# A change to a kernel

A Trainium2 kernel in raw Bass. Each change is traced through the code before it is run; then its result is given, and at the end why.

## The inputs

From the reference program:

~~~python
kernel_name = 'mk_decoder_postln_d4_seqx_r8_4b12df'
~~~

The reference program's inputs, by name, type and shape:

~~~text
x: float32 [32, 128, 128]
ctx_768: float32 [32, 128, 96]
mask_BxS_bf1: bool [32, 128]
mask_BxS2_bf1: bool [32, 128]
L0_attn_Wq: float32 [128, 128]
L0_attn_bq: float32 [128]
L0_attn_Wk: float32 [128, 128]
L0_attn_bk: float32 [128]
L0_attn_Wv: float32 [128, 128]
L0_attn_bv: float32 [128]
L0_attn_Wp: float32 [128, 128]
L0_attn_bp: float32 [128]
L0_attn_bias_table: float32 [249, 16]
L0_attn_temperature: float32 [1]
L0_xattn_Wq: float32 [128, 128]
L0_xattn_Wk: float32 [96, 128]
L0_xattn_Wv: float32 [96, 128]
L0_xattn_W_film_in: float32 [128, 256]
L0_xattn_b_film_in: float32 [256]
L0_xattn_W_film_out: float32 [128, 256]
L0_xattn_b_film_out: float32 [256]
L0_xattn_g_norm_in: float32 [128]
L0_xattn_b_norm_in: float32 [128]
L0_xattn_g_norm_out: float32 [128]
L0_xattn_b_norm_out: float32 [128]
L0_xattn_g_ffn: float32 [128]
L0_xattn_b_ffn: float32 [128]
L0_xattn_W1: float32 [128, 512]
L0_xattn_b1: float32 [512]
L0_xattn_W2: float32 [512, 128]
L0_xattn_b2: float32 [128]
L0_xattn_log_dt: float32 [128]
L0_xattn_A_re: float32 [128, 64]
L0_xattn_A_im: float32 [128, 64]
L0_xattn_C_re: float32 [128, 64]
L0_xattn_C_im: float32 [128, 64]
L0_xattn_D_skip: float32 [128]
L0_xattn_mod_gate: float32 []
L0_ffn_slot_init: float32 [64, 128]
L0_ffn_slot_scale: float32 [64, 1]
L0_ffn_w1: float32 [64, 256]
L0_ffn_b1: float32 [64]
L0_ffn_w2: float32 [64, 64]
L0_ffn_b2: float32 [64]
L0_ffn_gru_wih: float32 [384, 128]
L0_ffn_gru_whh: float32 [384, 128]
L0_ffn_gru_bih: float32 [384]
L0_ffn_gru_bhh: float32 [384]
L0_ffn_wv: float32 [128, 128]
L0_ffn_bv: float32 [128]
L0_ffn_wo: float32 [128, 128]
L0_ffn_bo: float32 [128]
L0_ffn_tau: float32 [1]
L1_attn_Wq: float32 [128, 128]
L1_attn_bq: float32 [128]
L1_attn_Wk: float32 [128, 128]
L1_attn_bk: float32 [128]
L1_attn_Wv: float32 [128, 128]
L1_attn_bv: float32 [128]
L1_attn_Wo: float32 [128, 128]
L1_attn_bo: float32 [128]
L1_xattn_Wq: float32 [128, 512]
L1_xattn_Wk: float32 [96, 512]
L1_xattn_Wv: float32 [96, 512]
L1_xattn_Wout: float32 [512, 128]
L1_xattn_bout: float32 [128]
L1_ffn_ln1_w: float32 [128]
L1_ffn_ln2_w: float32 [128]
L1_ffn_Wq: float32 [128, 128]
L1_ffn_Wk: float32 [128, 32]
L1_ffn_Wv: float32 [128, 32]
L1_ffn_Wo: float32 [128, 128]
L1_ffn_Wr: float32 [128, 8]
L1_ffn_Wg: float32 [8, 128, 256]
L1_ffn_Wu: float32 [8, 128, 256]
L1_ffn_Wd: float32 [8, 256, 128]
L2_attn_Wq: float32 [128, 128]
L2_attn_bq: float32 [128]
L2_attn_Wk: float32 [128, 128]
L2_attn_bk: float32 [128]
L2_attn_Wv: float32 [128, 128]
L2_attn_bv: float32 [128]
L2_attn_Wo: float32 [128, 128]
L2_attn_bo: float32 [128]
L2_xattn_Wq: float32 [128, 128]
L2_xattn_bq: float32 [128]
L2_xattn_Wk: float32 [96, 128]
L2_xattn_bk: float32 [128]
L2_xattn_Wv: float32 [96, 128]
L2_xattn_bv: float32 [128]
L2_xattn_W1: float32 [128, 256]
L2_xattn_b1: float32 [256]
L2_xattn_W2: float32 [256, 128]
L2_xattn_b2: float32 [128]
L2_ffn_We: float32 [8, 128, 128]
L2_ffn_be: float32 [8, 128]
L2_ffn_Wg: float32 [8, 128]
L2_ffn_bg: float32 [8]
L3_attn_W_qkv: float32 [128, 3072]
L3_attn_W_out: float32 [1024, 128]
L3_xattn_Wq: float32 [128, 128]
L3_xattn_bq: float32 [128]
L3_xattn_Wk: float32 [96, 128]
L3_xattn_bk: float32 [128]
L3_xattn_Wv: float32 [96, 128]
L3_xattn_bv: float32 [128]
L3_xattn_Wo: float32 [128, 128]
L3_xattn_bo: float32 [128]
L3_ffn_gate_w: float32 [8, 128]
L3_ffn_gate_b: float32 [8]
L3_ffn_expert_w: float32 [8, 128, 128]
L3_ffn_expert_b: float32 [8, 128]
~~~

## The kernel

This version passes the check below. Parts that the changes do not touch are left out, as marked.

~~~python
from contextlib import ExitStack
import numpy as np
import concourse.bass as bass
from concourse import mybir
ALU = mybir.AluOpType
ACT = mybir.ActivationFunctionType
AX = mybir.AxisListType
F32 = mybir.dt.float32
BF16 = mybir.dt.bfloat16
U8 = mybir.dt.uint8
U32 = mybir.dt.uint32
I32 = mybir.dt.int32
P = 128
# ... lines 14 to 16 left out
STEPS = NB // 2
D64 = 64
NE = 8
NS = 64
D16 = 16
H16, D8 = 16, 8
# ... lines 23 to 29 left out
        self.sem, self.base, self.per = sem, base, per
    def at(self, step, n):
        return step * self.per + (self.base + n)
class Signals:
    def __init__(self, nc):
        self.nc, self.last, self.of = nc, {}, (0, "")
# ... lines 36 to 39 left out
        self.last, self.of = {}, (self.of[0] + 1, name)
# ... lines 41 to 46 left out
        self.last[name] = (c, steps)
        return c
    def pair(self, name, per=1, steps=STEPS):
        return [self.one(f"{name}{s}", per, steps) for s in range(2)]
    def ring(self, name, n, per, steps=STEPS):
# ... lines 52 to 56 left out
def head_mask():
# ... lines 58 to 61 left out
def host_pack(I):
    A = []
# ... lines 64 to 69 left out
    put("const", "iota8", rows(np.tile(np.arange(NE, dtype=np.float32), NB)))
# ... lines 71 to 82 left out
    bias = g(n + "bias_table")[rel]
# ... lines 84 to 212 left out
class Kernel:
    def __init__(self, nc, ctx, table, pack, x, ctxT, masks, out):
        self.nc, self.ctx = nc, ctx
        self.sig = Signals(nc)
        self.x, self.ctxT_dram, self.masks, self.out = x, ctxT, masks, out
        self.pack_dram = pack
        self.X = self.sb("X", [P, NB, DM], F32)
        self.ctxT = self.sb("ctxT", [DC, NB, P], F32)
        self.place, self.span, o = {}, {}, 0
        for stage, name, r, c in table:
# ... lines 223 to 231 left out
        self.bank = [ctx.enter_context(nc.psum_tensor(f"bank{i}", [P, 512], F32)) for i in range(8)]
# ... lines 233 to 238 left out
        self.loaded = {s: ctx.enter_context(nc.semaphore(f"weights_loaded{s}")) for s in self.span}
        self.x_loaded = ctx.enter_context(nc.semaphore("x_loaded"))
        self.ctx_loaded = ctx.enter_context(nc.semaphore("ctx_loaded"))
# ... lines 242 to 244 left out
    def sb(self, name, shape, dt):
        return self.ctx.enter_context(self.nc.sbuf_tensor(name, shape, dt))
    def w(self, name):
        stage, r, o, c = self.place[name]
        tile = self.consts if stage == "const" else self.weights[BUFFER[stage]]
        return tile[0:r, o:o + c]
    def load_weights(self, eng, stage):
        if stage in self.span:
            a, b = self.span[stage]
            tile = self.consts if stage == "const" else self.weights[BUFFER[stage]]
# ... lines 255 to 296 left out
def rms_root(k, pool, ms, s, t, mean_square, plus_eps, root):
# ... lines 298 to 300 left out
    k.nc.gpsimd.tensor_tensor(ms[:, s, 2:3], ms[:, s, 1:2], k.neg_half[:, 0:1],
                              ALU.pow).then_inc(root[s].sem, 1)
class Tail:
    def __init__(self, k, ctx, name, steps=STEPS):
        sig = k.sig
        self.k, self.nc = k, k.nc
        self.r = ctx.enter_context(k.nc.sbuf_tensor(name + "r", [P, 2, DM], F32))
        self.st = ctx.enter_context(k.nc.sbuf_tensor(name + "st", [P, 2, 6], F32))
        self.mv = ctx.enter_context(k.nc.sbuf_tensor(name + "mv", [P, 2, 2], F32))
        self.rs = ctx.enter_context(k.nc.sbuf_tensor(name + "rstd", [P, 2, 2], F32))
        self.summed = sig.pair("summed", 1, steps)
        self.halves = sig.pair("ln_halves", 1, steps)
        self.moments = sig.pair("ln_moments", 1, steps)
        self.var_eps = sig.pair("ln_var_eps", 1, steps)
        self.rstd_sb = sig.pair("ln_rstd", 1, steps)
        self.written = sig.pair("x_written", 1, steps)
    def stats(self, dve, t, s):
        nc = self.nc
        dve.wait_ge(self.summed[s].sem, self.summed[s].at(t, 1))
        nc.vector.bn_stats(self.st[:, s, :], self.r[:, s, :]).then_inc(self.halves[s].sem, 1)
        dve.wait_ge(self.halves[s].sem, self.halves[s].at(t, 1))
        nc.vector.tensor_copy(self.k.carry[:, 1:2], self.k.carry[:, 0:1])
        nc.vector.bn_aggr(self.mv[:, s, :], self.st[:, s, :]).then_inc(self.moments[s].sem, 1)
    def rstd(self, pool, t, s):
        nc = self.nc
        pool.wait_ge(self.moments[s].sem, self.moments[s].at(t, 1))
        nc.gpsimd.tensor_tensor(self.rs[:, s, 0:1], self.mv[:, s, 1:2], self.k.eps[:, 0:1],
                                ALU.add).then_inc(self.var_eps[s].sem, 1)
        pool.wait_ge(self.var_eps[s].sem, self.var_eps[s].at(t, 1))
        nc.gpsimd.tensor_tensor(self.rs[:, s, 1:2], self.rs[:, s, 0:1], self.k.neg_half[:, 0:1],
                                ALU.pow).then_inc(self.rstd_sb[s].sem, 1)
    def apply(self, dve, t, s):
        nc = self.nc
        dve.wait_ge(self.rstd_sb[s].sem, self.rstd_sb[s].at(t, 1))
        nc.vector.tensor_scalar(self.k.X[:, 2 * t + s, :], self.r[:, s, :], self.mv[:, s, 0:1],
                                self.rs[:, s, 1:2], ALU.subtract, ALU.mult).then_inc(self.written[s].sem, 1)
def attention8(k, stage, name, cross=False, bias=False, mlp=False, grouped=None, scale=D8 ** -0.5):
    k.sig.new_stage(name)
    nc, sig = k.nc, k.sig
    with ExitStack() as ctx:
        def sb(what, shape, dt=F32):
            return ctx.enter_context(nc.sbuf_tensor(f"{name}_{what}", shape, dt))
        xs = sb("xs", [P, 2, DM])
# ... lines 344 to 346 left out
        qT, kT = qk[:, :, 0, :], qk[:, :, 1, :]
        if grouped is not None:
            turned = sb("turned", [P, 2, 4, P])
            xn = sb("xn", [P, 2, DM])
            ms = sb("ms", [P, 2, 4])
            rms_in = sig.pair("rms_in")
            rms_eps = sig.pair("rms_eps")
            rms_rs = sig.pair("rms_rs")
            xn_sb = sig.pair("xn_sb")
            turned_sb = sig.pair("turned_sb")
        if mlp:
            hid = sb("hid", [P, 2, 2, P])
            hid_ps = sig.pair("hid_ps")
            hid_sb = sig.pair("hid_sb")
        qTm = sb("qTm", [P, 2, H16, P])
        q16 = sb("q16", [P, 2, P], BF16)
        k16m = sb("k16m", [P, 2, H16, P], BF16)
        if bias:
            bias16 = sb("bias16", [P, H16 * P], BF16)
        v1 = sb("v1", [P, 2, H16, D8 + 1])
        nm = sb("nm", [P, 2, H16], BF16)
        nmT = sb("nmT", [P, 2, P], BF16)
        pT = sb("pT", [P, 2, H16, P])
        rs = sb("rs", [P, 2, H16])
        o = sb("o", [P, 2, DM])
        oT = sb("oT", [P, 2, P])
        xb = sb("xb", [P, 2, DM])
        tail = Tail(k, ctx, name)
        r, r_sb, x_out = tail.r, tail.summed, tail.written
        sc = sb("sc", [P, 4])
        sq = sb("sq", [P, 2, DM]) if grouped is not None else None
        A, B, C, O = k.bank[0], k.bank[1], k.bank[2], k.bank[3]
        ring = k.bank[4:8]
        ident = k.w("ident")
        added = bias or grouped is not None
        src_x = xs if grouped is None else xn
        src_ready = staged = sig.pair("staged")
        if grouped is not None:
            src_ready = xn_sb
        xT_ps = sig.pair("xT_ps")
        xT_sb = sig.pair("xT_sb")
        qk_ps = sig.pair("qk_ps")
        v_ps = sig.pair("v_ps")
        q_sb = sig.pair("q_sb")
        k_sb = sig.pair("k_sb")
        v_sb = sig.pair("v_sb")
        qm_sb = sig.pair("qm_sb")
        km16_sb = sig.pair("km16_sb")
        bias16_sb = sig.one("bias16_sb", 1, 1)
        filled = sig.ring("scores_in_bank", 4, 4)
        max_read = sig.ring("max_read", 4, 2)
        nmT_ps = sig.pair("nmT_ps")
        nmT_sb = sig.pair("nmT_sb")
        p_sb = sig.pair("p_sb", 4)
        o_ps = sig.pair("o_ps")
        o_sb = sig.pair("o_sb")
        oT_ps = sig.pair("oT_ps")
# ... lines 404 to 410 stand in the diff
            def _(sp):
# ... lines 412 to 431 stand in the diff
                    for s in range(2):
                        if grouped is not None:
                            pool.wait_ge(turned_sb[s].sem, turned_sb[s].at(t, 1))
                            pool.wait_ge(p_sb[s].sem, p_sb[s].at(t, 0))
                            nc.gpsimd.tensor_tensor(qk[:, s], turned[:, s, 0:2, :], turned[:, s, 2:4, :],
                                                    ALU.add).then_inc(k_sb[s].sem, 1)
                        q_ready = q_sb if grouped is None else k_sb
                        pool.wait_ge(q_ready[s].sem, q_ready[s].at(t, 1))
                        pool.wait_ge(p_sb[s].sem, p_sb[s].at(t, 0))
                        nc.gpsimd.tensor_tensor(
# ... lines 442 to 478 stand in the diff
                                             ACT.Copy).then_inc(nmT_sb[s].sem, 1)
                        for j in range(4):
                            if j == 0:
                                act.wait_ge(o_ps[s].sem, o_ps[s].at(t, 0))
                            act.wait_ge(filled[j].sem, filled[j].at(t, 3 + s))
# ... lines 484 to 489 stand in the diff
                        if mlp:
                            act.wait_ge(hid_ps[s].sem, hid_ps[s].at(t, 1))
                            for c in range(2):
# ... lines 493 to 500 stand in the diff
                    nc.vector.tensor_scalar(sc[:, 0:1], k.w(name + "temp"), 0.1, 10.0, ALU.max,
                                            ALU.min).then_inc(const.sem, 1)
                    dve.wait_ge(const.sem, const.base + 2)
                    nc.vector.tensor_scalar(sc[:, 2:3], sc[:, 0:1], float(np.float32(np.sqrt(DM))), None,
# ... lines 505 to 603 stand in the diff
                        else:
                            pe.wait_ge(b_read[0].sem, b_read[0].at(t, 1))
                        src = cs[:, s, :] if cross else xT[:, s, :]
                        nc.tensor.matmul(B[:, 0:P], k.w(name + "Wq"), xT[:, s, :], start=True, stop=True)
                        if grouped is not None:
                            nc.tensor.matmul(B[:, 2 * P:3 * P], k.w(name + "Wq_swapped"), src, start=True, stop=True)
# ... lines 610 to 621 stand in the diff
                            if s == 0:
                                pe.wait_ge(p_sb[1].sem, p_sb[1].at(t, 0))
                            else:
                                pe.wait_ge(max_read[j].sem, max_read[j].at(t, 1))
                            if bias:
                                nc.tensor.matmul(ring[j][:], k.ident_bf[:], bias16[:, 512 * j:512 * j + 512],
                                                 start=True, stop=False)
                            if grouped is not None:
                                nc.tensor.matmul(ring[j][:], k.ident_bf[:], k.causal[:, 0].rearrange("p h q -> p (h q)"),
                                                 start=True, stop=False)
                            nc.tensor.matmul(ring[j][:], q16[:, s, :],
                                             k16m[:, s, 4 * j:4 * j + 4, :].rearrange("p h q -> p (h q)"),
                                             start=not added, stop=True).then_inc(filled[j].sem, 1)
                    for s in range(2):
# ... lines 636 to 641 stand in the diff
                        pe.wait_ge(qm_sb[s].sem, qm_sb[s].at(t, 1))
                        for j in range(4):
                            if s == 0:
                                pe.wait_ge(max_read[j].sem, max_read[j].at(t, 2))
                            else:
                                pe.wait_ge(p_sb[0].sem, p_sb[0].at(t, j + 1))
                            if bias:
                                nc.tensor.matmul(ring[j][:], ident, k.w(name + "bias_kq")[:, 512 * j:512 * j + 512],
                                                 start=True, stop=False, skip_group_check=True)
                            if grouped is not None:
                                nc.tensor.matmul(ring[j][:], k.ident_bf[:], k.causal[:, 1].rearrange("p h q -> p (h q)"),
                                                 start=True, stop=False, skip_group_check=True)
                            nc.tensor.matmul(ring[j][:], kT[:, s, :],
                                             qTm[:, s, 4 * j:4 * j + 4, :].rearrange("p h q -> p (h q)"),
                                             start=not added, stop=False, skip_group_check=True)
                            for i in range(4):
# ... lines 658 to 663 stand in the diff
                        if s == 0:
                            pe.wait_ge(o_sb[1].sem, o_sb[1].at(t, 0))
                        else:
                            pe.wait_ge(o_sb[0].sem, o_sb[0].at(t, 1))
                        for h in range(H16):
# ... lines 669 to 699 stand in the diff
    C2 = heads // 2
    UN = heads // 4
    VN = heads * D64 // 512
    W1 = D64 + 1
    QK = 2 * C2 if rope else C2
    ANY = QK + 2 * VN + 2
    with ExitStack() as ctx:
        def sb(what, shape, dt=F32):
            return ctx.enter_context(nc.sbuf_tensor(f"{name}_{what}", shape, dt))
        xs = sb("xs", [P, 2, DM])
        cs = sb("cs", [DC, 2, P])
        xT = sb("xT", [P, 2, P])
        qk = sb("qk", [P, 2, C2, 2, P])
        qk16 = sb("qk16", [P, 2, C2, 2, P], BF16) if rope else qk
        turned = sb("turned", [P, 2, 2, 2 * P]) if rope else None
        v1 = sb("v1", [P, 2, heads, W1])
        nm = sb("nm", [P, 2, P], BF16)
        nmT = sb("nmT", [P, 2, P], BF16)
        pT = sb("pT", [P, heads, P])
        rs = sb("rs", [P, 4])
        o = sb("o", [P, heads, D64])
        oT = sb("oT", [P, C2, P])
        xb = sb("xb", [P, 2, DM])
        tail = Tail(k, ctx, name)
        A, proj, O = k.bank[0], k.bank[1:3], k.bank[3]
        ring = k.bank[4:8]
        ident = k.w("ident")
        src = cs if cross else xT
        staged = sig.pair("staged")
        xT_ps = sig.pair("xT_ps")
        xT_sb = sig.pair("xT_sb")
        proj_ps = sig.ring("proj_ps", 2, ANY // 2)
        proj_read = sig.ring("proj_read", 2, (ANY - 2 - (QK if rope else 0)) // 2)
        turned_sb = sig.one("turned_units", QK, STEPS)
        qk_sb = sig.one("qk_units", QK, STEPS)
        qk16_sb = sig.one("qk16_sb", 2, STEPS)
        filled = sig.ring("scores_in_bank", UN, 4)
        max_read = sig.ring("max_read", UN, 2)
        nm_sb = sig.pair("nm_both")
        nmT_ps = sig.pair("nmT_ps")
        nmT_sb = sig.pair("nmT_sb")
        p_sb = sig.pair("p_sb", UN)
        o_ps = sig.pair("o_units_ps", UN)
        rs_sb = sig.pair("rs_units", UN)
        o_sb = sig.pair("o_units", UN)
        oT_ps = sig.pair("oT_banks_ps", C2 // 4)
        oT_sb = sig.pair("oT_banks", C2 // 4)
        xb_sb = sig.pair("xb_sb")
        const = sig.one("stage_const", 1, 1)
        def unit_heads(j):
            return [8 * (j // 2) + 2 * i + j % 2 for i in range(4)]
        with nc.Block() as block:
# ... lines 752 to 755 left out
            def _(pool):
                nc.gpsimd.memset(nm[:], 0.0)
                nc.gpsimd.memset(v1[:], 1.0).then_inc(const.sem, 1)
                pool.wait_ge(k.loaded[stage], 16)
                pool.wait_ge(k.ctx_loaded, 16)
                with pool.Fori(0, STEPS) as t:
                    for s in range(2):
                        pool.wait_ge(xT_ps[s].sem, xT_ps[s].at(t, 0))
                        if cross:
                            pool.wait_ge(nmT_ps[s].sem, nmT_ps[s].at(t, 0))
                            nc.gpsimd.tensor_copy(cs[:, s, :], k.ctxT[:, 2 * t + s, :])
                        if rope:
                            pool.wait_ge(tail.summed[s].sem, tail.summed[s].at(t, 0))
                        nc.gpsimd.tensor_copy(xs[:, s, :], k.X[:, 2 * t + s, :]).then_inc(staged[s].sem, 1)
                    for u in range(QK if rope else 0):
                        if u == 0:
                            pool.wait_ge(p_sb[1].sem, p_sb[1].at(t, 0))
                        pool.wait_ge(turned_sb.sem, turned_sb.at(t, u + 1))
                        nc.gpsimd.tensor_tensor(qk[:, u // C2, u % C2].rearrange("p s q -> p (s q)"),
                                                turned[:, u % 2, 0, :], turned[:, u % 2, 1, :],
                                                ALU.add).then_inc(qk_sb.sem, 1)
                    for s in range(2):
                        if not rope:
                            pool.wait_ge(tail.summed[s].sem, tail.summed[s].at(t, 0))
                            pool.wait_ge(staged[s].sem, staged[s].at(t, 1))
                            nc.gpsimd.tensor_tensor(xb[:, s, :], xs[:, s, :], k.w(name + "bo"),
                                                    ALU.add).then_inc(xb_sb[s].sem, 1)
# ... lines 783 to 785 left out
            def _(act):
                act.wait_ge(k.loaded[stage], 16)
                act.wait_ge(const.sem, const.base + 1)
                with act.Fori(0, STEPS) as t:
                    for s in range(2):
                        act.wait_ge(xT_ps[s].sem, xT_ps[s].at(t, 1))
                        nc.scalar.activation(xT[:, s, :], A[:, 0:P], ACT.Copy).then_inc(xT_sb[s].sem, 1)
                    for u in range(0 if rope else QK):
                        act.wait_ge(proj_ps[u % 2].sem, proj_ps[u % 2].at(t, u // 2 + 1))
                        nc.scalar.activation(qk[:, u // (C2 // 2), 2 * (u % (C2 // 2)):2 * (u % (C2 // 2)) + 2]
                                             .rearrange("p c s q -> p (c s q)"), proj[u % 2][:],
                                             ACT.Copy).then_inc(proj_read[u % 2].sem, 1)
                    for s in range(2):
                        act.wait_ge(o_ps[s].sem, o_ps[s].at(t, 0))
                        for i in range(VN):
                            u = QK + VN * s + i
                            act.wait_ge(proj_ps[u % 2].sem, proj_ps[u % 2].at(t, u // 2 + 1))
                            nc.scalar.activation(v1[:, s, 8 * i:8 * i + 8, 0:D64],
# ... lines 804 to 822 left out
            def _(dve):
                dve.wait_ge(k.loaded[stage], 16)
                dve.wait_ge(const.sem, const.base + 1)
                with dve.Fori(0, STEPS) as t:
# ... lines 827 to 848 left out
                    for s in range(2):
                        for j in range(UN):
                            dve.wait_ge(o_ps[s].sem, o_ps[s].at(t, j + 1))
                            ov = O[:, 0:4 * W1].rearrange("p (h d) -> p h d", d=W1)
# ... lines 853 to 918 left out
                            nc.tensor.matmul(proj[u % 2][:], src[:, s, :], k.w(name + "Wv")[:, 512 * i:512 * i + 512],
                                             start=True, stop=True).then_inc(proj_ps[u % 2].sem, 1)
# ... lines 921 to 997 left out
def attention_relu(k, stage, name):
    k.sig.new_stage(name)
    nc, sig = k.nc, k.sig
    with ExitStack() as ctx:
        def sb(what, shape, dt=F32):
            return ctx.enter_context(nc.sbuf_tensor(f"{name}_{what}", shape, dt))
        xs = sb("xs", [P, 2, DM])
        xb = sb("xb", [P, 2, DM])
        xT = sb("xT", [P, 2, P])
        qT = sb("qT", [P, 2, P])
# ... lines 1008 to 1011 left out
        tail = Tail(k, ctx, name)
        bank = lambda s, i: k.bank[4 * s + i]
        staged = sig.pair("staged")
        xT_ps, xT_sb = sig.pair("xT_ps"), sig.pair("xT_sb")
        q_ps, q_sb = sig.pair("q_ps"), sig.pair("q_sb")
# ... lines 1017 to 1019 left out
        y_ps, xb_sb = sig.pair("y_ps"), sig.pair("xb_sb")
        with nc.Block() as block:
# ... lines 1022 to 1034 left out
                        nc.gpsimd.tensor_tensor(xb[:, s, :], xs[:, s, :], k.w(name + "bo"),
                                                ALU.add).then_inc(xb_sb[s].sem, 1)
# ... lines 1037 to 1039 left out
            def _(act):
                act.wait_ge(k.loaded[stage], 16)
                with act.Fori(0, STEPS) as t:
# ... lines 1043 to 1045 left out
                    for s in range(2):
                        act.wait_ge(q_ps[s].sem, q_ps[s].at(t, 1))
                        nc.scalar.activation(qT[:, s, :], bank(s, 1)[:, 0:P], ACT.Relu,
                                             bias=k.w(name + "bq")).then_inc(q_sb[s].sem, 1)
# ... lines 1050 to 1103 left out
                        nc.tensor.matmul(bank(s, 3)[:, 0:DM], aT[:, s, :], k.w(name + "Wo"), start=True,
                                         stop=True).then_inc(y_ps[s].sem, 1)
def attention_linear(k, stage, name):
    k.sig.new_stage(name)
    nc, sig = k.nc, k.sig
    with ExitStack() as ctx:
        def sb(what, shape, dt=F32):
            return ctx.enter_context(nc.sbuf_tensor(f"{name}_{what}", shape, dt))
        HT = sb("HT", [P, NB, P])
        xs = sb("xs", [P, 2, DM])
        staged = sig.pair("staged")
        xT_ps, xT_sb = sig.pair("xT_ps"), sig.pair("xT_sb")
        with nc.Block() as block:
# ... lines 1117 to 1123 left out
            def _(act):
                act.wait_ge(k.loaded[stage], 16)
                with act.Fori(0, STEPS) as t:
                    for s in range(2):
                        act.wait_ge(xT_ps[s].sem, xT_ps[s].at(t, 1))
                        nc.scalar.activation(HT[:, 2 * t + s, :], k.bank[s][:, 0:P], ACT.Identity,
                                             bias=k.w("positions")[:, bass.ds(2 * t + s, 1)]).then_inc(xT_sb[s].sem, 1)
# ... lines 1131 to 1142 left out
        v1 = sb("v1", [P, 2, 2, DM])
# ... lines 1144 to 1147 left out
        k_sb, v_sb, q_sb = sig.pair("k_sb"), sig.pair("v_sb"), sig.pair("q_sb")
# ... lines 1149 to 1152 left out
        y_ps, y_sb = sig.pair("y_ps"), sig.pair("y_sb")
# ... lines 1154 to 1177 left out
                                             bias=k.w(name + "bo")).then_inc(y_sb[s].sem, 1)
# ... lines 1179 to 1245 left out
                        nc.tensor.matmul(k.bank[2 * s][:, 0:P], k.w(name + "Wo"), att[:, s, :], start=True,
                                         stop=True).then_inc(y_ps[s].sem, 1)
        tail = Tail(k, ctx, name)
# ... lines 1249 to 1280 left out
def film_conv(k, stage, name):
    nc, sig = k.nc, k.sig
# ... lines 1283 to 1289 left out
    with ExitStack() as outer:
        def keep(what, shape, dt=F32):
            return outer.enter_context(nc.sbuf_tensor(f"{name}_{what}", shape, dt))
# ... lines 1293 to 1296 left out
        with ExitStack() as mid:
            def hold(what, shape, dt=F32):
                return mid.enter_context(nc.sbuf_tensor(f"{name}_{what}", shape, dt))
# ... lines 1300 to 1302 left out
            with ExitStack() as ctx:
                def sb(what, shape, dt=F32):
                    return ctx.enter_context(nc.sbuf_tensor(f"{name}_{what}", shape, dt))
# ... lines 1306 to 1349 left out
                        def link(ins):
                            n[0] += 1
                            ins.then_inc(step.sem, 1)
                            dve.wait_ge(step.sem, n[0])
# ... lines 1354 to 1428 left out
                xs = sb("xs", [P, 2, DM])
                cx = sb("cx", [DC, 2, P])
                xb = sb("xb", [P, 2, DM])
                gate = sb("gate_now", [P, 2, 1])
                xT, qT = sb("xT", [P, 2, P]), sb("qT", [P, 2, P])
                kT = sb("kT", [P, 2, heads, P])
                v = sb("v", [P, 2, DM])
                sc = sb("sc", [P, 2, heads, P])
# ... lines 1437 to 1660 left out
                                nc.tensor.matmul(bank(s, 3)[:, 2 * P:3 * P], cx[:, s, :], k.w(name + "Wv"),
                                                 start=True, stop=True).then_inc(v_ps[s].sem, 1)
# ... lines 1663 to 1878 left out
    nc, sig = k.nc, k.sig
# ... lines 1880 to 1894 left out
        A, B = k.bank[0], k.bank[1]
# ... lines 1896 to 1899 left out
                def link(ins):
                    n[0] += 1
                    ins.then_inc(step.sem, 1)
                    dve.wait_ge(step.sem, step.base + n[0])
# ... lines 1904 to 1934 left out
        xs = sb("xs", [P, 2, DM])
        xT = sb("xT", [P, 2, P])
        hT = sb("hT", [NS, 2, P])
        bank = lambda s, i: k.bank[4 * s + i]
        staged = sig.pair("staged")
        xT_ps, xT_sb = sig.pair("xT_ps"), sig.pair("xT_sb")
        hid_ps, hid_sb = sig.pair("hid_ps"), sig.pair("hid_sb")
# ... lines 1942 to 2003 left out
        oT = sb("oT", [P, 2, P])
        xb = sb("xb", [P, 2, DM])
        tail = Tail(k, ctx, name)
        staged, xb_sb = sig.pair("staged"), sig.pair("xb_sb")
# ... lines 2008 to 2015 left out
        sv_ps, sv_sb, oT_ps, oT_sb, y_ps = (sig.pair(n) for n in ("sv_ps", "sv_sb", "oT_ps", "oT_sb", "y_ps"))
# ... lines 2017 to 2034 left out
                        nc.gpsimd.tensor_tensor(xb[:, s, :], x1[:, s, 0:DM], k.w(name + "bo"),
                                                ALU.add).then_inc(xb_sb[s].sem, 1)
# ... lines 2037 to 2115 left out
                        nc.vector.tensor_tensor(sv[:, s, :], bank(s, 3)[0:NS, 0:DM], k.w(name + "bv"),
                                                ALU.add).then_inc(sv_sb[s].sem, 1)
# ... lines 2118 to 2164 left out
    nc, sig = k.nc, k.sig
# ... lines 2166 to 2168 left out
        xs = sb("xs", [P, 2, DM])
        xn = sb("xn", [P, 2, DM])
        sq = sb("sq", [P, 2, DM])
        ms = sb("ms", [P, 2, 4])
        xT = sb("xT", [P, 2, P])
        staged = sig.pair("staged")
        rms_in, rms_eps, rms_rs = sig.pair("rms_in"), sig.pair("rms_eps"), sig.pair("rms_rs")
        xn_sb = sig.pair("xn_sb")
        xT_ps, xT_sb = sig.pair("xT_ps"), sig.pair("xT_sb", 2)
# ... lines 2178 to 2180 left out
        bank = lambda s, i: k.bank[4 * s + i]
# ... lines 2182 to 2237 left out
    nc, sig = k.nc, k.sig
# ... lines 2239 to 2258 left out
                def link(ins):
                    n[0] += 1
                    ins.then_inc(step.sem, 1)
                    dve.wait_ge(step.sem, step.base + n[0])
# ... lines 2263 to 2290 left out
    nc, sig = k.nc, k.sig
# ... lines 2292 to 2300 left out
        tail = Tail(k, ctx, name + "e_")
# ... lines 2302 to 2306 left out
        y_ps = sig.one("experts_ps", NE, STEPS)
# ... lines 2308 to 2391 left out
    nc, sig = k.nc, k.sig
# ... lines 2393 to 2401 left out
        xb = sb("xb", [P, 2, DM])
        tail = Tail(k, ctx, name)
        bank = lambda s, i: k.bank[4 * s + i]
        staged = sig.pair("staged")
        wT_ps, wT_sb = sig.pair("wT_ps"), sig.pair("wT_sb")
        bias_ps, xb_sb = sig.pair("bias_ps"), sig.pair("xb_sb")
        y_ps = sig.pair("y_ps")
# ... lines 2409 to 2472 left out
    nc, sig = k.nc, k.sig
# ... lines 2474 to 2476 left out
        xs = sb("xs", [P, 2, DM])
# ... lines 2478 to 2488 left out
        xT_ps, xT_sb = sig.pair("xT_ps"), sig.pair("xT_sb")
# ... lines 2490 to 2511 left out
                def link(ins):
                    n[0] += 1
                    ins.then_inc(step.sem, 1)
                    dve.wait_ge(step.sem, step.base + n[0])
# ... lines 2516 to 2551 left out
    nc, sig = k.nc, k.sig
# ... lines 2553 to 2557 left out
        tail = Tail(k, ctx, name)
# ... lines 2559 to 2563 left out
        y_ps = sig.pair("y_ps")
# ... lines 2565 to 2688 left out
~~~

## The check

Each version is built for the chip and then run in the instruction-level simulator with its race detector on. The run must end, and the outputs must be finite and agree with the reference within bounds. A version can fail by a data race, a semaphore race, a deadlock, NaN or inf, wrong values, a read of memory that it has not written, or a refusal by the build. The simulator fills memory that was never written with NaN and refuses most reads of bytes that still belong to an earlier tile.

## Change 1, to the kernel above

~~~diff
--- before.py
+++ after.py
@@ -404,7 +404,7 @@
         oT_sb = sig.pair("oT_sb")
         y_ps = sig.pair("y_ps")
         xb_sb = sig.pair("xb_sb")
-        dve_step = sig.pair("dve_step", 1)
+        rs_sb = sig.pair("rs_sb")
         const = sig.one("stage_const", 4, 1)
         with nc.Block() as block:
             @block.sync
@@ -412,20 +412,14 @@
                 k.load_weights(sp, k.next_stage(stage))
             @block.gpsimd
             def _(pool):
-                nc.gpsimd.memset(nmT[:], 0.0)
-                nc.gpsimd.memset(v1[:], 1.0).then_inc(const.sem, 1)
-                pool.wait_ge(k.loaded[stage], 16)
-                if cross:
-                    pool.wait_ge(k.ctx_loaded, 16)
-                with pool.Fori(0, STEPS) as t:
+                def stage_in(t):
                     for s in range(2):
                         pool.wait_ge(xT_ps[s].sem, xT_ps[s].at(t, 0))
-                        if grouped is not None:
-                            pool.wait_ge(x_out[s].sem, x_out[s].at(t, 0))
                         if cross:
                             pool.wait_ge(v_ps[s].sem, v_ps[s].at(t, 0))
                             nc.gpsimd.tensor_copy(cs[:, s, :], k.ctxT[:, 2 * t + s, :])
                         nc.gpsimd.tensor_copy(xs[:, s, :], k.X[:, 2 * t + s, :]).then_inc(staged[s].sem, 1)
+                def spread_queries(t):
                     for s in range(2):
                         if grouped is not None:
                             rms_root(k, pool, ms, s, t, rms_in, rms_eps, rms_rs)
@@ -442,37 +436,55 @@
                             qTm[:, s], qT[:, s, :].unsqueeze(1).to_broadcast([P, H16, P]),
                             k.w("head_mask").unsqueeze(2).to_broadcast([P, H16, P]),
                             ALU.mult).then_inc(qm_sb[s].sem, 1)
-                        if grouped is not None:
-                            continue
+                def residual(t):
+                    for s in range(2):
                         pool.wait_ge(r_sb[s].sem, r_sb[s].at(t, 0))
                         pool.wait_ge(staged[s].sem, staged[s].at(t, 1))
-                        nc.gpsimd.tensor_tensor(xb[:, s, :], xs[:, s, :], k.w(name + "bo"),
-                                                ALU.add).then_inc(xb_sb[s].sem, 1)
+                        if grouped is not None:
+                            nc.gpsimd.tensor_copy(xb[:, s, :], xs[:, s, :]).then_inc(xb_sb[s].sem, 1)
+                        else:
+                            nc.gpsimd.tensor_tensor(xb[:, s, :], xs[:, s, :], k.w(name + "bo"),
+                                                    ALU.add).then_inc(xb_sb[s].sem, 1)
+                def roots(t):
                     for s in range(2):
                         if grouped is None:
                             tail.rstd(pool, t, s)
+                nc.gpsimd.memset(nmT[:], 0.0)
+                nc.gpsimd.memset(v1[:], 1.0).then_inc(const.sem, 1)
+                pool.wait_ge(k.loaded[stage], 16)
+                if cross:
+                    pool.wait_ge(k.ctx_loaded, 16)
+                stage_in(0)
+                spread_queries(0)
+                residual(0)
+                with pool.Fori(0, STEPS - 1) as t:
+                    stage_in(t + 1)
+                    spread_queries(t + 1)
+                    roots(t)
+                    residual(t + 1)
+                roots(STEPS - 1)
             @block.scalar
             def _(act):
-                act.wait_ge(k.loaded[stage], 16)
-                if bias:
-                    act.wait_ge(const.sem, const.base + 4)
-                    nc.scalar.activation(bias16[:], k.w(name + "bias_qk"), ACT.Copy).then_inc(bias16_sb.sem, 1)
-                with act.Fori(0, STEPS) as t:
+                def mean_squares(t):
                     for s in range(2):
                         if grouped is not None:
                             act.wait_ge(staged[s].sem, staged[s].at(t, 1))
                             nc.scalar.activation(sq[:, s, :], xs[:, s, :], ACT.Square, scale=DM ** -0.5,
                                                  accum_out=ms[:, s, 0:1]).then_inc(rms_in[s].sem, 1)
+                def projected(t):
                     for s in range(2):
                         act.wait_ge(xT_ps[s].sem, xT_ps[s].at(t, 1))
                         nc.scalar.activation(xT[:, s, :], A[:, 0:P], ACT.Copy).then_inc(xT_sb[s].sem, 1)
                         if grouped is not None:
                             continue
                         act.wait_ge(qk_ps[s].sem, qk_ps[s].at(t, 1))
+                        act.wait_ge(qm_sb[s].sem, qm_sb[s].at(t, 0))
+                        act.wait_ge(km16_sb[s].sem, km16_sb[s].at(t, 0))
                         nc.scalar.activation(qT[:, s, :], B[:, 0:P], ACT.Identity,
                                              bias=k.w(name + "bq")).then_inc(q_sb[s].sem, 1)
                         nc.scalar.activation(kT[:, s, :], B[:, P:2 * P], ACT.Identity,
                                              bias=k.w(name + "bk")).then_inc(k_sb[s].sem, 1)
+                def exponentials(t):
                     for s in range(2):
                         act.wait_ge(nmT_ps[s].sem, nmT_ps[s].at(t, 1))
                         nc.scalar.activation(nmT[0:H16, s, :], A[0:H16, 0:P // 2].bitcast(BF16),
@@ -484,6 +496,7 @@
                             nc.scalar.activation(
                                 pT[:, s, 4 * j:4 * j + 4, :].rearrange("p h q -> p (h q)"), ring[j][:], ACT.Exp,
                                 scale=sc[:, 1:2] if bias else scale).then_inc(p_sb[s].sem, 1)
+                def outputs(t):
                     for s in range(2):
                         act.wait_ge(oT_ps[s].sem, oT_ps[s].at(t, 1))
                         nc.scalar.activation(oT[:, s, :], A[:, 0:P], ACT.Copy).then_inc(oT_sb[s].sem, 1)
@@ -493,8 +506,90 @@
                                 last = nc.scalar.activation(hid[:, s, c, :], B[:, P * c:P * c + P], ACT.Relu,
                                                             bias=k.w(f"{name}b1_{c}"))
                             last.then_inc(hid_sb[s].sem, 1)
+                act.wait_ge(k.loaded[stage], 16)
+                if bias:
+                    act.wait_ge(const.sem, const.base + 4)
+                    nc.scalar.activation(bias16[:], k.w(name + "bias_qk"), ACT.Copy).then_inc(bias16_sb.sem, 1)
+                mean_squares(0)
+                projected(0)
+                with act.Fori(0, STEPS - 1) as t:
+                    mean_squares(t + 1)
+                    exponentials(t)
+                    projected(t + 1)
+                    outputs(t)
+                exponentials(STEPS - 1)
+                outputs(STEPS - 1)
             @block.vector
             def _(dve):
+                def spread_keys(t):
+                    for s in range(2):
+                        if grouped is not None:
+                            dve.wait_ge(rms_rs[s].sem, rms_rs[s].at(t, 1))
+                            dve.wait_ge(xT_ps[s].sem, xT_ps[s].at(t, 0))
+                            nc.vector.scalar_tensor_tensor(
+                                out=xn[:, s, :], in0=xs[:, s, :], scalar=ms[:, s, 2:3], in1=k.w(name + "ln1_w"),
+                                op0=ALU.mult, op1=ALU.mult).then_inc(xn_sb[s].sem, 1)
+                    for s in range(2):
+                        if grouped is not None:
+                            dve.wait_ge(qk_ps[s].sem, qk_ps[s].at(t, 1))
+                            dve.wait_ge(k_sb[s].sem, k_sb[s].at(t, 0))
+                            nc.vector.tensor_tensor(turned[:, s].rearrange("p a q -> p (a q)"), B[:],
+                                                    k.w("rope8"), ALU.mult).then_inc(turned_sb[s].sem, 1)
+                    for s in range(2):
+                        dve.wait_ge(max_read[3].sem, max_read[3].at(t, 0))
+                        if grouped is None:
+                            dve.wait_ge(q_sb[s].sem, q_sb[s].at(t, 1))
+                        dve.wait_ge(k_sb[s].sem, k_sb[s].at(t, 1))
+                        nc.vector.tensor_copy(q16[:, s, :], qT[:, s, :])
+                        nc.vector.tensor_tensor(
+                            k16m[:, s], kT[:, s, :].unsqueeze(1).to_broadcast([P, H16, P]),
+                            k.w("head_mask").unsqueeze(2).to_broadcast([P, H16, P]),
+                            ALU.mult).then_inc(km16_sb[s].sem, 1)
+                def values(t):
+                    for s in range(2):
+                        dve.wait_ge(v_ps[s].sem, v_ps[s].at(t, 1))
+                        dve.wait_ge(o_ps[s].sem, o_ps[s].at(t, 0))
+                        v = C[:, P * s:P * s + P].rearrange("p (h d) -> p h d", d=D8)
+                        if grouped is not None:
+                            nc.vector.tensor_copy(v1[:, s, :, 0:D8], v).then_inc(v_sb[s].sem, 1)
+                        else:
+                            nc.vector.tensor_tensor(v1[:, s, :, 0:D8], v,
+                                                    k.w(name + "bv").rearrange("p (h d) -> p h d", d=D8),
+                                                    ALU.add).then_inc(v_sb[s].sem, 1)
+                def maxima(t):
+                    for s in range(2):
+                        for j in range(4):
+                            dve.wait_ge(filled[j].sem, filled[j].at(t, 1 + s))
+                            if j == 0:
+                                dve.wait_ge(nmT_ps[s].sem, nmT_ps[s].at(t, 0))
+                            nc.vector.tensor_reduce(
+                                nm[:, s, 4 * j:4 * j + 4], ring[j][:].rearrange("p (h q) -> p h q", q=P),
+                                AX.X, ALU.max, negate=True).then_inc(max_read[j].sem, 1)
+                def normalised(t):
+                    for s in range(2):
+                        dve.wait_ge(o_ps[s].sem, o_ps[s].at(t, 1))
+                        ov = O[:, 0:H16 * (D8 + 1)].rearrange("p (h d) -> p h d", d=D8 + 1)
+                        nc.vector.reciprocal(rs[:, s, :], ov[:, :, D8]).then_inc(rs_sb[s].sem, 1)
+                        dve.wait_ge(rs_sb[s].sem, rs_sb[s].at(t, 1))
+                        dve.wait_ge(oT_ps[s].sem, oT_ps[s].at(t, 0))
+                        nc.vector.tensor_tensor(
+                            o[:, s, :].rearrange("p (h d) -> p h d", d=D8), ov[:, :, 0:D8],
+                            rs[:, s, :].unsqueeze(2).to_broadcast([P, H16, D8]), ALU.mult).then_inc(o_sb[s].sem, 1)
+                def summed(t):
+                    for s in range(2):
+                        dve.wait_ge(y_ps[s].sem, y_ps[s].at(t, 1))
+                        dve.wait_ge(xb_sb[s].sem, xb_sb[s].at(t, 1))
+                        dve.wait_ge(x_out[s].sem, x_out[s].at(t, 0))
+                        nc.vector.tensor_tensor(r[:, s, :], C[:, 2 * P:3 * P], xb[:, s, :], ALU.add).then_inc(r_sb[s].sem, 1)
+                        if grouped is not None:
+                            dve.wait_ge(r_sb[s].sem, r_sb[s].at(t, 1))
+                            nc.vector.tensor_scalar(grouped[:, 2 * t + s, :], r[:, s, :], -100.0, 100.0, ALU.max,
+                                                    ALU.min).then_inc(x_out[s].sem, 1)
+                            continue
+                        tail.stats(dve, t, s)
+                    for s in range(2):
+                        if grouped is None:
+                            tail.apply(dve, t, s)
                 dve.wait_ge(k.loaded[stage], 16)
                 dve.wait_ge(const.sem, const.base + 1)
                 if bias:
@@ -505,99 +600,30 @@
                                             ALU.mult).then_inc(const.sem, 1)
                     dve.wait_ge(const.sem, const.base + 3)
                     nc.vector.reciprocal(sc[:, 1:2], sc[:, 2:3]).then_inc(const.sem, 1)
-                else:
-                    nc.vector.memset(sc[:, 0:1], 0.0).then_inc(const.sem, 3)
-                with dve.Fori(0, STEPS) as t:
-                    steps = [0, 0]
-                    def link(ins, s):
-                        steps[s] += 1
-                        ins.then_inc(dve_step[s].sem, 1)
-                        dve.wait_ge(dve_step[s].sem, dve_step[s].at(t, steps[s]))
-                    def spread_keys(t, s):
-                        if grouped is None:
-                            dve.wait_ge(q_sb[s].sem, q_sb[s].at(t, 1))
-                        dve.wait_ge(k_sb[s].sem, k_sb[s].at(t, 1))
-                        nc.vector.tensor_copy(q16[:, s, :], qT[:, s, :])
-                        nc.vector.tensor_tensor(
-                            k16m[:, s], kT[:, s, :].unsqueeze(1).to_broadcast([P, H16, P]),
-                            k.w("head_mask").unsqueeze(2).to_broadcast([P, H16, P]),
-                            ALU.mult).then_inc(km16_sb[s].sem, 1)
-                    for s in range(2):
-                        if grouped is not None:
-                            dve.wait_ge(rms_rs[s].sem, rms_rs[s].at(t, 1))
-                            dve.wait_ge(xT_ps[s].sem, xT_ps[s].at(t, 0))
-                            nc.vector.scalar_tensor_tensor(
-                                out=xn[:, s, :], in0=xs[:, s, :], scalar=ms[:, s, 2:3], in1=k.w(name + "ln1_w"),
-                                op0=ALU.mult, op1=ALU.mult).then_inc(xn_sb[s].sem, 1)
-                    for s in range(2):
-                        if grouped is not None:
-                            dve.wait_ge(qk_ps[s].sem, qk_ps[s].at(t, 1))
-                            dve.wait_ge(k_sb[s].sem, k_sb[s].at(t, 0))
-                            nc.vector.tensor_tensor(turned[:, s].rearrange("p a q -> p (a q)"), B[:],
-                                                    k.w("rope8"), ALU.mult).then_inc(turned_sb[s].sem, 1)
-                        dve.wait_ge(v_ps[s].sem, v_ps[s].at(t, 1))
-                        dve.wait_ge(o_ps[s].sem, o_ps[s].at(t, 0))
-                        if grouped is not None:
-                            nc.vector.tensor_copy(v1[:, s, :, 0:D8],
-                                                  C[:, 0:P].rearrange("p (h d) -> p h d", d=D8)).then_inc(v_sb[s].sem, 1)
-                        else:
-                            nc.vector.tensor_tensor(
-                                v1[:, s, :, 0:D8], C[:, 0:P].rearrange("p (h d) -> p h d", d=D8),
-                                k.w(name + "bv").rearrange("p (h d) -> p h d", d=D8),
-                                ALU.add).then_inc(v_sb[s].sem, 1)
-                        if grouped is None:
-                            spread_keys(t, s)
-                    for s in range(2):
-                        if grouped is not None:
-                            spread_keys(t, s)
-                        for j in range(4):
-                            dve.wait_ge(filled[j].sem, filled[j].at(t, 1 + s))
-                            if j == 0:
-                                dve.wait_ge(nmT_ps[s].sem, nmT_ps[s].at(t, 0))
-                            nc.vector.tensor_reduce(
-                                nm[:, s, 4 * j:4 * j + 4], ring[j][:].rearrange("p (h q) -> p h q", q=P),
-                                AX.X, ALU.max, negate=True).then_inc(max_read[j].sem, 1)
-                    for s in range(2):
-                        dve.wait_ge(o_ps[s].sem, o_ps[s].at(t, 1))
-                        ov = O[:, 0:H16 * (D8 + 1)].rearrange("p (h d) -> p h d", d=D8 + 1)
-                        link(nc.vector.reciprocal(rs[:, s, :], ov[:, :, D8]), s)
-                        dve.wait_ge(oT_ps[s].sem, oT_ps[s].at(t, 0))
-                        nc.vector.tensor_tensor(
-                            o[:, s, :].rearrange("p (h d) -> p h d", d=D8), ov[:, :, 0:D8],
-                            rs[:, s, :].unsqueeze(2).to_broadcast([P, H16, D8]), ALU.mult).then_inc(o_sb[s].sem, 1)
-                    for s in range(2):
-                        dve.wait_ge(y_ps[s].sem, y_ps[s].at(t, 1))
-                        if grouped is not None:
-                            nc.vector.tensor_tensor(r[:, s, :], C[:, 0:P], xs[:, s, :], ALU.add).then_inc(r_sb[s].sem, 1)
-                            dve.wait_ge(r_sb[s].sem, r_sb[s].at(t, 1))
-                            nc.vector.tensor_scalar(grouped[:, 2 * t + s, :], r[:, s, :], -100.0, 100.0, ALU.max,
-                                                    ALU.min).then_inc(x_out[s].sem, 1)
-                            continue
-                        dve.wait_ge(xb_sb[s].sem, xb_sb[s].at(t, 1))
-                        dve.wait_ge(x_out[s].sem, x_out[s].at(t, 0))
-                        nc.vector.tensor_tensor(r[:, s, :], C[:, 0:P], xb[:, s, :], ALU.add).then_inc(r_sb[s].sem, 1)
-                        tail.stats(dve, t, s)
-                    for s in range(2):
-                        if grouped is None:
-                            tail.apply(dve, t, s)
+                spread_keys(0)
+                values(0)
+                with dve.Fori(0, STEPS - 1) as t:
+                    maxima(t)
+                    spread_keys(t + 1)
+                    normalised(t)
+                    values(t + 1)
+                    summed(t)
+                maxima(STEPS - 1)
+                normalised(STEPS - 1)
+                summed(STEPS - 1)
             @block.tensor
             def _(pe):
-                pe.wait_ge(k.loaded[stage], 16)
-                if bias:
-                    pe.wait_ge(bias16_sb.sem, bias16_sb.base + 1)
-                if cross:
-                    pe.wait_ge(k.ctx_loaded, 16)
-                with pe.Fori(0, STEPS) as t:
+                def project(t, before):
                     for s in range(2):
                         pe.wait_ge(src_ready[s].sem, src_ready[s].at(t, 1))
-                        if s == 0:
-                            pe.wait_ge(oT_sb[1].sem, oT_sb[1].at(t, 0))
-                        else:
+                        if s == 1:
                             pe.wait_ge(xT_sb[0].sem, xT_sb[0].at(t, 1))
+                        elif before is not None:
+                            pe.wait_ge(nmT_sb[1].sem, nmT_sb[1].at(before, 1))
                         nc.tensor.transpose(A[:, 0:P], src_x[:, s, :], ident).then_inc(xT_ps[s].sem, 1)
                         pe.wait_ge(xT_sb[s].sem, xT_sb[s].at(t, 1))
-                        if mlp and s == 0:
-                            pe.wait_ge(hid_sb[1].sem, hid_sb[1].at(t, 0))
+                        if mlp and s == 0 and before is not None:
+                            pe.wait_ge(hid_sb[1].sem, hid_sb[1].at(before, 0))
                         b_read = k_sb if grouped is None else turned_sb
                         if s == 0:
                             pe.wait_ge(b_read[1].sem, b_read[1].at(t, 0))
@@ -610,12 +636,11 @@
                             nc.tensor.matmul(B[:, 3 * P:4 * P], k.w(name + "Wk_swapped"), src, start=True, stop=True)
                         nc.tensor.matmul(B[:, P:2 * P], k.w(name + "Wk"), src, start=True,
                                          stop=True).then_inc(qk_ps[s].sem, 1)
-                        if s == 0:
-                            pe.wait_ge(r_sb[1].sem, r_sb[1].at(t, 0))
-                        else:
-                            pe.wait_ge(v_sb[0].sem, v_sb[0].at(t, 1))
-                        nc.tensor.matmul(C[:, 0:P], src, k.w(name + "Wv"), start=True,
+                        if s == 0 and before is not None:
+                            pe.wait_ge(r_sb[1].sem, r_sb[1].at(before, 0))
+                        nc.tensor.matmul(C[:, P * s:P * s + P], src, k.w(name + "Wv"), start=True,
                                          stop=True).then_inc(v_ps[s].sem, 1)
+                def score(t):
                     for s in range(2):
                         pe.wait_ge(km16_sb[s].sem, km16_sb[s].at(t, 1))
                         for j in range(4):
@@ -636,6 +661,9 @@
                         pe.wait_ge(max_read[3].sem, max_read[3].at(t, 1 + s))
                         if s == 1:
                             pe.wait_ge(nmT_sb[0].sem, nmT_sb[0].at(t, 1))
+                        else:
+                            pe.wait_ge(oT_sb[1].sem, oT_sb[1].at(t, 0))
+                            pe.wait_ge(xT_sb[1].sem, xT_sb[1].at(t, 1))
                         nc.tensor.transpose(A[0:H16, 0:P // 2].bitcast(BF16), nm[:, s, :],
                                             k.ident_bf[:]).then_inc(nmT_ps[s].sem, 1)
                         pe.wait_ge(nmT_sb[s].sem, nmT_sb[s].at(t, 1))
@@ -658,6 +686,7 @@
                                 last = nc.tensor.matmul(ring[j][:, P * i:P * i + P], k.head_row[:, 4 * j + i, :],
                                                         nmT[:, s, :], start=False, stop=True, skip_group_check=True)
                             last.then_inc(filled[j].sem, 1)
+                def weigh(t):
                     for s in range(2):
                         pe.wait_ge(p_sb[s].sem, p_sb[s].at(t, 4))
                         pe.wait_ge(v_sb[s].sem, v_sb[s].at(t, 1))
@@ -669,31 +698,52 @@
                             last = nc.tensor.matmul(O[:, h * (D8 + 1):(h + 1) * (D8 + 1)], pT[:, s, h, :],
                                                     v1[:, s, h, :], start=True, stop=True)
                         last.then_inc(o_ps[s].sem, 1)
+                def project_out(t, after):
                     for s in range(2):
                         pe.wait_ge(o_sb[s].sem, o_sb[s].at(t, 1))
                         if s == 1:
                             pe.wait_ge(oT_sb[0].sem, oT_sb[0].at(t, 1))
-                            pe.wait_ge(r_sb[0].sem, r_sb[0].at(t, 1))
+                        elif after is not None:
+                            pe.wait_ge(xT_sb[1].sem, xT_sb[1].at(after, 1))
                         else:
                             pe.wait_ge(nmT_sb[1].sem, nmT_sb[1].at(t, 1))
-                            pe.wait_ge(v_sb[1].sem, v_sb[1].at(t, 1))
                         nc.tensor.transpose(A[:, 0:P], o[:, s, :], ident).then_inc(oT_ps[s].sem, 1)
                         pe.wait_ge(oT_sb[s].sem, oT_sb[s].at(t, 1))
+                        if s == 0 and after is not None:
+                            pe.wait_ge(v_sb[1].sem, v_sb[1].at(after, 1))
+                        elif s == 1:
+                            pe.wait_ge(r_sb[0].sem, r_sb[0].at(t, 1))
                         if not mlp:
-                            nc.tensor.matmul(C[:, 0:P], oT[:, s, :], k.w(name + "Wo"), start=True,
+                            nc.tensor.matmul(C[:, 2 * P:3 * P], oT[:, s, :], k.w(name + "Wo"), start=True,
                                              stop=True).then_inc(y_ps[s].sem, 1)
                             continue
                         if s == 1:
                             pe.wait_ge(hid_sb[0].sem, hid_sb[0].at(t, 1))
+                        elif after is not None:
+                            pe.wait_ge(k_sb[1].sem, k_sb[1].at(after, 1))
                         for c in range(2):
                             last = nc.tensor.matmul(B[:, P * c:P * c + P], k.w(name + "W1")[:, P * c:P * c + P],
                                                     oT[:, s, :], start=True, stop=True)
                         last.then_inc(hid_ps[s].sem, 1)
                         pe.wait_ge(hid_sb[s].sem, hid_sb[s].at(t, 1))
                         for c in range(2):
-                            last = nc.tensor.matmul(C[:, 0:P], hid[:, s, c, :], k.w(name + "W2")[:, P * c:P * c + P],
-                                                    start=c == 0, stop=c == 1)
+                            last = nc.tensor.matmul(C[:, 2 * P:3 * P], hid[:, s, c, :],
+                                                    k.w(name + "W2")[:, P * c:P * c + P], start=c == 0, stop=c == 1)
                         last.then_inc(y_ps[s].sem, 1)
+                pe.wait_ge(k.loaded[stage], 16)
+                if bias:
+                    pe.wait_ge(bias16_sb.sem, bias16_sb.base + 1)
+                if cross:
+                    pe.wait_ge(k.ctx_loaded, 16)
+                project(0, None)
+                with pe.Fori(0, STEPS - 1) as t:
+                    score(t)
+                    project(t + 1, t)
+                    weigh(t)
+                    project_out(t, t + 1)
+                score(STEPS - 1)
+                weigh(STEPS - 1)
+                project_out(STEPS - 1, None)
 def attention64(k, stage, name, heads, cross=False, rope=False, scale=D64 ** -0.5):
     k.sig.new_stage(name)
     nc, sig = k.nc, k.sig
~~~

### Trace

1. The hunks, in order.
- `dve_step` becomes `rs_sb = sig.pair("rs_sb")`, one increment per step.
- Pool is split into `stage_in`, `spread_queries`, `residual` and `roots`. Order: stage_in(0), spread_queries(0), residual(0), then per t stage_in(t+1), spread_queries(t+1), roots(t), residual(t+1). In the grouped form `xb` becomes a copy of `xs`, and the `x_out` wait goes.
- ACT runs `mean_squares(t+1)`, `exponentials(t)`, `projected(t+1)`, `outputs(t)`. `projected` gains waits on `qm_sb` and `km16_sb`.
- DVE runs `maxima(t)`, `spread_keys(t+1)`, `normalised(t)`, `values(t+1)`, `summed(t)`. The `sc` memset with its +3 on `const` goes.
- PE runs `score(t)`, `project(t+1, t)`, `weigh(t)`, `project_out(t, t+1)`. Bank C now holds V at columns P*s and y at 2P:3P. The `v_sb[0]` wait between the two V matmuls goes, and the waits on banks A, B and C change.

2. `const` count. It is declared with per 4, but without bias only Pool's `memset(v1[:], 1.0).then_inc(const.sem, 1)` remains. DVE waits for `const.base + 1`. The wait for +4 is under `if bias:`, where DVE adds three. Could a later base depend on 4? `new_stage` does `self.last, self.of = {}, ...`, and attention8 calls it; the rest of that method is left out. The passing code already leaves declared counters short: `bias16_sb` without bias, and `q_sb` and `ln_moments` in the grouped form. The next base therefore does not visibly rest on complete counts. `sc` is read only under bias. No failure follows from the printed lines.

3. Pool buffers. At t=0, stage_in(1) waits for `xT_ps[s].at(1,0)`, base+1, so the transpose of xs(0) is done. residual(0) read xs(0) earlier on Pool, and each core keeps to its own partitions. The grouped readers of xs are ACT Square, closed by `rms_in` inside rms_root, and the DVE xn op, closed through `xn_sb` and the transpose. `summed` now reads xb, so the dropped x_out wait protects nothing there. residual(t+1) overwrites xb after `r_sb[s].at(t+1,0)`, that is, after summed(t). This closes.

4. qT, kT and the masked copies. ACT projected(1) overwrites qT and kT. qT readers are the Pool spread (`qm_sb.at(1,0)`) and the DVE q16 copy, which precedes the op that increments `km16_sb`. kT is also read by PE in score(0); exponentials(0) already waited for `filled[j].at(0,3)` and `at(0,4)` for all j. Pool's qTm(1) waits for `p_sb[s].at(1,0)`, four exps later than those matmuls. DVE overwrites q16 and k16m after `max_read[3].at(1,0)`, base+2, which follows both score fills. In the grouped form, qk waits for the same p_sb value. These close.

5. Bank A, first trip. project(0) makes two transposes, the second after xT_sb[0]. score(0) waits for `xT_sb[1].at(0,1)` before the nm transpose, and the second nm transpose follows nmT_sb[0]. project(1,0) waits for `nmT_sb[1].at(0,1)`. project_out(0,1) waits for `xT_sb[1].at(1,1)`. score(1) waits for `oT_sb[1].at(1,0)`, base+1. The last trip has `after` None and waits for nmT_sb[1]. Every reader is named but that of half 0 of `oT`, which `oT_sb[0].at(t, 1)` covers before the second transpose of project_out.

6. Bank B. project(t+1) waits for k_sb or turned_sb of half 1 from step t, and with mlp for `hid_sb[1].at(t,0)`, the reads of step t-1. project_out(t) writes hidden values after `k_sb[1].at(t+1,1)`. ACT's outputs(t) comes after projected(t+1), matching PE. The next project(t+2,t+1) waits for `hid_sb[1].at(t+1,0)`, which is the read of step t. Closed.

7. Bank C in the loop. Project(t+1) overwrites V(t). DVE ran values(t) and summed(t-1) before maxima(t), and score(t) waited for `max_read[j].at(t,2)`; the Trainium skill, "PSUM — Partial Sum Buffer", gives VectorE a strict FIFO. V(t+1) half 1 could meet the read of half 0, since v_sb[0] is no longer awaited. In the loop, values(t+1) follows normalised(t), which waits for `o_ps[s].at(t,1)` from weigh(t), issued after both V matmuls. Matmuls complete in program order. y is written after `v_sb[1].at(t+1,1)`, and its second half after `r_sb[0].at(t,1)`. The loop is ordered.

8. Bank C in the prologue is different: no normalised op precedes values(0). PE increments qk_ps[1] on Wk, then issues V into `C[:, P:2P]`. DVE finishes spread_keys(0), then waits only for `v_ps[0].at(0,1)` and reads `C[:, 0:P]`. Does anything order that read after V half 1? `k_sb[1]` descends from qk_ps[1], before the V matmul, so no semaphore does. The bytes are disjoint but the bank is shared; the same skill page says simultaneous TensorE write and VectorE read of one bank and quadrant collide, columns notwithstanding. The overlap in time is remote: after qk_ps[1], ACT must do two activations and DVE a 128-element copy and a 2048-element multiply, while PE has one 128-column matmul next, with no wait in front of it. That matmul needs no new input. This is an order by timing only.

9. O, ring, pT and nm. weigh waits for `o_sb[1].at(t,0)` and then o_sb[0]. Exps of t wait for `o_ps[s].at(t,0)` before pT. Score half 0 waits for p_sb[1] of the former step, half 1 for max_read. The key-side half 1 waits for `p_sb[0].at(t,j+1)`. v1(t+1) waits for `o_ps[s].at(t+1,0)`. rs is written, awaited through rs_sb, then read. All have a line.

10. Deadlock walk, t=0. ACT mean_squares(1) needs staged(1); Pool reaches it since residual(0) needs r_sb at base+0 and Pool's own staged(0). PE score(0) needs km16(0) and DVE maxima(0), both reachable. ACT exponentials(0) and projected(1) release spread_keys(1) and Pool's qm(1). In the grouped form both rms_root calls precede the turned waits, so DVE xn(1) runs. weigh(0) releases normalised(0); values(1) releases project_out(0,1); summed(0) releases Pool's roots(0) and residual(1). DVE apply then gets rstd. A middle trip repeats with +1. The last trip runs maxima, normalised and summed of STEPS-1, with xb(STEPS-1) from the last loop residual and roots(STEPS-1) outside it. No cycle.

11. Indices and operands. The loop reaches `2*(t+1)+s` at most 2*STEPS-1, block NB-1. C uses 384 of 512 fp32 columns, one bank. The V halves and y are single groups, and an earlier V that loses its written bits keeps its data, as that page states. The new Pool copy is SBUF to SBUF.

12. Weighing. Counts, data reuse and progress close. The riskiest new access is the prologue read of `C[:, 0:P]` beside the half-1 V matmul: the bytes are disjoint and the DVE masking work separates them in time, but no wait does. If the detector judges banks by order alone, it is a race met early in the first attention8. If it judges bytes and actual overlap, nothing fires. The forecast leans narrowly to a pass, with B as the alternative.

Verdict before the run: it passes the check (chance of passing: 62 in 100).

### Result

The version failed with a data race.

~~~text
PsumBankConflict: PSUM bank conflict (core 0): DVE READ(bank2) and the earlier PE WRITE(bank2) both use PSUM bank 2, partitions 0-31, and nothing orders them: the earlier instruction is PE instruction #8 and engine DVE is only synchronized with PE instructions through #7.
Prior Instruction I-470 :  PE Matmult out=[dt.float32@bank2_set+128:[[512, 128], [1, 128]]] in=[dt.float32@weights0_set+256:[[6656, 128], [1, 128]], dt.float32@L0_attn__xT_set+128:[[256, 128], [1, 128]]] start_tensor_calc=True stop_tensor_calc=True tile_size=(128, 128) tile_position=(0, 0)  update:S[L0_attn_1_v_ps1]++1
Current Instruction I-297 : DVE TensorTensor wait:S[L0_attn_1_o_ps0]>=0 out=[dt.float32@L0_attn__v1_set:[[288, 128], [9, 16], [1, 8]]] in=[dt.float32@bank2_set:[[512, 128], [1, 128]], dt.float32@weights0_set+514:[[6656, 128], [1, 128]]] op=AluOpType.add  update:S[L0_attn_1_v_sb0]++1
~~~

## Trying a fix

Step 8 found this fault. PE #8, I-470, is the half-1 V matmul at `bank2_set+128`, updating `v_ps1`; DVE I-297 is `values(0)` reading half 0. DVE is ordered only through #7. The read needs `v_ps[1]`; a PE wait on `v_sb[0]` would deadlock the loop through `normalised(t)` and `weigh(t)`.

~~~diff
--- before.py
+++ after.py
@@ -548,5 +548,5 @@
                 def values(t):
                     for s in range(2):
-                        dve.wait_ge(v_ps[s].sem, v_ps[s].at(t, 1))
+                        dve.wait_ge(v_ps[1].sem, v_ps[1].at(t, 1))
                         dve.wait_ge(o_ps[s].sem, o_ps[s].at(t, 0))
                         v = C[:, P * s:P * s + P].rearrange("p (h d) -> p h d", d=D8)
~~~

PE issues V half 0 before half 1, so `v_ps[1].at(t, 1)` covers both writes for both reads, and the next write to bank C waits for `v_sb[1]`, or for maxima that follow the reads. Half 1 of `project` needs `k_sb[0]` or `turned_sb[0]`; what these need from DVE precedes `values`, so no cycle arises. No count changes. The remaining risk is a second fault in another form of `attention8` that this early stop hid. Chance of passing: 85 in 100.

The patched version failed with a data race.

~~~text
RaceCondition: Single-core race (core 0)
WRITE(L0_attn__xs) without proper synchronization with prior op READ(L0_attn__xs) which is Pool instruction #16, but this WRITE is only synchronized with Pool instructions through #12.
Prior Instruction I-109 :  PL TensorTensor wait:S[L0_attn_1_staged0]>=1 out=[dt.float32@L0_attn__xb_set:[[256, 128], [1, 128]]] in=[dt.float32@L0_attn__xs_set:[[256, 128], [1, 128]], dt.float32@weights0_set+642:[[6656, 128], [1, 128]]] op=AluOpType.add  update:S[L0_attn_1_xb_sb0]++1
Current Instruction I-121 :  PL TensorCopy out=[dt.float32@L0_attn__xs_set:[[256, 128], [1, 128]]] in=[dt.float32@X_set:R[Pool_tmp_128][[4096, 128], [1, 128]]]  update:S[L0_attn_1_staged0]++1
~~~

### A second try, on top of the first

The first fault is gone: the run no longer stops at bank 2, and a second fault that it hid now shows. Pool #16, I-109, is `residual` reading `xs[:, 0, :]` into `xb`; I-121 is the `tensor_copy` of the following `stage_in(t + 1)` overwriting those bytes. Pool is synchronized only through its own #12. `xT_ps[s].at(t, 0)` descends from `staged`, which precedes the residual, so it covers PE's read but not Pool's. Program order on Pool is not taken as completion, contrary to step 3. In the old order `roots` stood between them, and its `moments` wait descended from `xb_sb`; the change moved `residual` after `roots`. The repair has to supply a completion wait on that read: `xb_sb[s].at(t, 0)` in `stage_in`, which serves the grouped copy too.

~~~diff
--- before.py
+++ after.py
@@ -416,4 +416,5 @@
                     for s in range(2):
                         pool.wait_ge(xT_ps[s].sem, xT_ps[s].at(t, 0))
+                        pool.wait_ge(xb_sb[s].sem, xb_sb[s].at(t, 0))
                         if cross:
                             pool.wait_ge(v_ps[s].sem, v_ps[s].at(t, 0))
~~~

In `stage_in(t + 1)` the wait asks for base+t+1, which `residual(t)` supplies before it on Pool; in `stage_in(0)` it asks for base alone. It adds no cycle and no increment. The other reuse on Pool is closed by completions: `qTm` and the grouped `qk` through `p_sb`, `cs` through `v_ps`, `xb` through `r_sb`, `rs` through `moments`, `ms` through `rms_in`. The risk left is a hazard in the grouped, cross or mlp form, not reached yet. Chance of passing: 84 in 100.

The patched version passed the check.

The run confirms both waits together on the forms it ran; the patched version was not run on a chip. They cure both reports with real completion order, and no run tested the `xb_sb` hunk without the `v_ps[1]` one. Given up: the half-0 V read can no longer start beside the half-1 V matmul, and Pool waits for its residual before restaging. "In the old order `roots` stood between them" holds for the ungrouped form only; the old grouped form had no Pool residual. The clause "the change moved `residual` after `roots`" names the wrong move: `residual(t)` still precedes `roots(t)`, but `stage_in(t + 1)` now comes between them. The reported pair is `residual(0)` and the `stage_in(1)` of the first trip, with `roots(0)` only after both.

## Why change 1 failed

The deciding rule for the first fault is on the PSUM page of the Trainium skill: for two engines the bank and quadrant are the unit, so disjoint columns do not help. Before the change, `pe.wait_ge(v_sb[0].sem, v_sb[0].at(t, 1))` held the half-1 V matmul back until DVE had read half 0.

The second fault has its own rule: the detector does not take program order on Pool as completion. A Pool write over bytes that an earlier Pool instruction read needs a wait that descends from the completion of that read or of a later Pool compute instruction, or an explicit drain of Pool. Formerly `tail.rstd` supplied one through `moments`.

A chip collides on the bank only if the accesses coincide. The matmul has no remaining wait after Wk, while DVE follows two ACT activations and runs a 2048-element multiply, so overlap is improbable though not excluded. For the `xs` pair, the operands start at partition 0 on both sides, so each Q7 core overwrites only what it read itself; harm on a chip is unlikely.

The trace in hindsight. Step 8 found the exact pair and wrote "This is an order by timing only". Step 12 then went wrong: "If it judges bytes and actual overlap, nothing fires", and leaned to a pass. It assumed, unchecked, that the detector might accept timing. The check fails a data race, so a pair that no wait orders had to be counted as a likely failure, and the disjoint columns gave no reason to lean to a pass.

Step 3 also failed, as the second run showed. It named Pool's own read of `xs` in `residual(0)` and dismissed it with "each core keeps to its own partitions". That argument is about the chip; the detector asked for a completion wait. For each buffer that Pool both reads and later overwrites, the step had to name the wait that covers the completion of the read. Placing `stage_in(t + 1)` ahead of `roots(t)` had removed it. Step 12 carried the error on with "Counts, data reuse and progress close": the reuse of `xs` did not close.

To carry over. When a change packs two matmul outputs into separate columns of one PSUM bank and drops the wait between them, check in the prologue as well as the loop that a semaphore orders each read against the other half's write, before it or after it. When it also reorders one engine's own work, look for the completion wait between a Pool read and the next Pool write of the same bytes; neither timing nor program order satisfies this check there.
